# A change to a kernel

A Trainium2 kernel in raw Bass. Each change is traced through the code before it is run; then its result is given, and at the end why.

## The inputs

The reference program's inputs, by name, type and shape:

~~~text
x: float32 [12500, 128]
src: int32 [200000]
dst: int32 [200000]
edge_weight1: float32 [200000, 1]
L0_gnn_W1: float32 [256, 256]
L0_gnn_b1: float32 [256]
L0_gnn_W2: float32 [512, 128]
L0_gnn_b2: float32 [128]
L1_gnn_W_in: float32 [128, 128]
L1_gnn_b_in: float32 [128]
L1_gnn_Wq: float32 [2, 128, 128]
L1_gnn_bq: float32 [2, 128]
L1_gnn_Wk: float32 [2, 128, 128]
L1_gnn_bk: float32 [2, 128]
L1_gnn_Wv: float32 [2, 128, 128]
L1_gnn_bv: float32 [2, 128]
L1_gnn_We: float32 [2, 1, 128]
L1_gnn_Wskip: float32 [2, 128, 128]
L1_gnn_bskip: float32 [2, 128]
L1_gnn_Wbeta: float32 [2, 384, 1]
L1_gnn_bn_gamma: float32 [2, 128]
L1_gnn_bn_beta: float32 [2, 128]
~~~

## The kernel

This version passes the check below. Parts that the changes do not touch are left out, as marked.

~~~python
from contextlib import ExitStack, contextmanager
import concourse.bass as bass
from concourse import mybir
ALU = mybir.AluOpType
ACT = mybir.ActivationFunctionType
AX_X = mybir.AxisListType.X
F32 = mybir.dt.float32
I32 = mybir.dt.int32
P = 128
N = 12500
E = 200000
D = 128
# ... lines 13 to 18 left out
NB = -(-N // P)
NP = NB * P
CH = 32
GR = 4
KG = CH // GR
STEPS = -(-(-(-E // P) + NB - 1) // (P)) * P
# ... lines 25 to 27 left out
SJ = STEPS // P
HALVES = ((0, SJ // 2), (SJ // 2, SJ))
RW = 3 * P + 2
GB = 7
# ... lines 32 to 35 left out
MW = D + 1
RING = 2 * CH
# ... lines 38 to 40 left out
TILES = -(-E // (P * GR)) * GR
GROUPS = TILES // GR
RG = RING // GR
SB = RG * GR
LAPS, REST = divmod(GROUPS, 2 * RG)
EARLY = 8
ZEROED = 4
BEHIND = RG // 2
# ... lines 49 to 54 left out
assert REST < RG and SB * (2 * LAPS + 1) <= STEPS
COLS = 16
PERIOD = 2 * CH
SETS = 2
SET_LEN = COLS * PERIOD // GR
LAST_COL = tuple(-(-P * (q + 1) // COLS) - 1 for q in range(SETS))
MADE_AT = tuple(GR * (f + 2) for f in LAST_COL)
MADE_GAP = MADE_AT[1] - MADE_AT[0]
MADE_PLACES = 2 * SETS
SCALAR, VECTOR = 0, 1
# ... lines 65 to 75 stand in the diff
    for maker in makers:
        for q in range(SETS):
            if (tile - maker - MADE_AT[q]) % PERIOD == 0:
                return maker, q
# ... lines 80 to 88 stand in the diff
LAST_COLS = {-(-P * (k + 1) // COLS) - 1: k for k in range(MADE)}
TURN = 4
LOAD_AT = 3
TURNS = -(-NB // TURN)
def last_use_of(tile):
    return min(tile + NB, STEPS - 1) // GR + 1
def rows_landed(k, lap, makers, since):
    tiles = [(n * RG + k) * GR + i for n in range(lap + 1) for i in range(GR)]
    return sum(not is_made(tile, makers, since) for tile in tiles)
# ... lines 98 to 100 left out
        self.eng, self.sem, self.base, self.n = eng, sem, 0, 0
    def link(self, ins):
        self.n += 1
        ins.then_inc(self.sem, 1)
        self.eng.wait_ge(self.sem, self.base + self.n)
# ... lines 106 to 120 left out
def room(nc, phase):
    with ExitStack() as ctx:
        def sb(name, shape, dt=F32):
            return ctx.enter_context(nc.sbuf_tensor(f"{phase}_{name}", shape, dt))
        def psum(name, shape):
            return ctx.enter_context(nc.psum_tensor(f"{phase}_{name}", shape, F32))
        sems = []
        def sem(name):
            sems.append(nc.alloc_semaphore(f"{phase}_{name}"))
            return sems[-1]
# ... lines 131 to 137 left out
def declare(nc, t, ctx):
    def dram(name, shape, dt=F32):
        return nc.dram_tensor(name, shape, dt, kind="Internal").ap()
    def sb(name, shape, dt=F32):
        return ctx.enter_context(nc.sbuf_tensor(name, shape, dt))
    t.b_d = dram("block_of_step", [NC_, CH], I32)
    t.edge_d = dram("edge_records", [P, RK, STEPS])
    t.list_d = dram("tile_places_and_needs", [NC_, CH + KG], I32)
    t.place1_d = dram("place_of_step_in_first_pass", [STEPS], I32)
    t.place2_d = dram("place_of_step", [STEPS], I32)
    t.need_d = dram("tile_groups_for_step", [STEPS], I32)
    t.last_d = dram("step_groups_to_last_use", [STEPS], I32)
# ... lines 150 to 163 left out
    t.wq = sb("query_weights", [P, QW])
    t.bq = sb("query_bias", [P, QW])
    t.inv = sb("inverse_degree", [P, NB])
    t.lift = sb("softmax_shift", [P, NB])
    t.iota = sb("iota_row", [P, P])
    t.ident = sb("identity", [P, P])
    t.minus = sb("minus_partition", [P, 1])
# ... lines 171 to 177 stand in the diff
def setup_phase(nc, t, x, edge_rows, last_dst, src_cols):
    with room(nc, "setup") as (sb, psum, sem):
        norm = InputNorm(t, x, sb, sem)
        lastd = sb("lastd", [P, STEPS], I32)
        lastr = sb("lastr", [SJ, P], I32)
        tile = sb("tile", [P, STEPS])
# ... lines 184 to 191 left out
        ti = sb("ti", [P, SJ], I32)
# ... lines 193 to 197 left out
        tci = sb("tci", [SJ, P], I32)
        bi = sb("bi", [SJ, P], I32)
        tnext = sb("tnext", [SJ, P])
        tnext_i = sb("tnext_i", [SJ, P], I32)
        slot = sb("slot", [SJ, P], I32)
        need = sb("need", [SJ, P], I32)
        held = sb("held", [SJ, P], I32)
# ... lines 205 to 210 stand in the diff
        finf = sb("finf", [SJ, P])
        lastuse = sb("lastuse", [SJ, P], I32)
        rec = t.qreg[:, 0:SJ * RW].bitcast(I32).rearrange("p (j w) -> p j w", w=RW)
        pen = t.acc[:, 0:SJ * PW].rearrange("p (j w) -> p j w", w=PW)
        erec = t.acc[:, SJ * PW:SJ * PW + RK * STEPS].rearrange("p (k s) -> p k s", k=RK)
# ... lines 216 to 232 left out
        rows_in = [sem(f"rows_in{n}") for n in range(len(HALVES))]
# ... lines 234 to 237 left out
        with nc.Block() as block:
            @block.sync
            def _(sp):
                with nc.allow_non_contiguous_dma("small tables"):
# ... lines 242 to 247 left out
                    for table, rows_i in ((t.need_d, need), (t.last_d, lastuse),
                                          (t.b_d.rearrange("c b -> (c b)"), bi)):
                        sp.dma_start(table.rearrange(by_row, p=P), rows_i[:, :]).then_inc(tables_out, 16)
# ... lines 251 to 255 left out
                    for n, (lo, hi) in enumerate(HALVES):
# ... lines 257 to 269 left out
            def _(pool):
# ... lines 271 to 279 left out
                def gather(k):
                    for j in range(k * GR, k * GR + GR):
                        to = place_of(j, BY_VECTOR)
                        pool.indirect_dma_start(t.ring[:, to * MW:to * MW + D], None, t.h_d,
                                                bass.IndirectOffsetOnAxis(ap=t.ring_src[:, 0, j:j + 1],
# ... lines 285 to 291 left out
                for n, (lo, hi) in enumerate(HALVES):
                    for j in range(lo, hi):
                        pool.indirect_dma_start(rec[:, j, :], None, edge_rows,
                                                bass.IndirectOffsetOnAxis(ap=ti[:, j:j + 1], axis=0)).then_inc(rows_in[n], 16)
# ... lines 296 to 298 left out
            def _(dve):
                link = Chain(dve, chain_v).link
                dve.wait_ge(iotas, 7)
                link(dve.tensor_scalar(t.ident[:, :], t.iota[:, :], part[:, 0:1], None, ALU.is_equal))
                link(dve.tensor_scalar(t.minus[:, :], part[:, 0:1], -1.0, None, ALU.mult))
                link(dve.tensor_scalar(first[:, :], first[:, :], 0.0, None, ALU.max))
                def records(n):
# ... lines 306 to 308 left out
                    dve.wait_ge(rows_in[n], 16 * (hi - lo))
# ... lines 310 to 321 left out
                                           df[:, lo:hi, 0:1].to_broadcast(part_of), ALU.subtract))
                    dve.wait_ge(pen_zero, 3)
                    link(dve.tensor_tensor(pen[:, lo:hi, 2 * P + 1:3 * P + 1], df[:, lo:hi, :],
                                           df[:, lo:hi, P - 1:P].to_broadcast(part_of), ALU.subtract))
                    dve.tensor_scalar(pen[:, lo:hi, :], pen[:, lo:hi, :], 0.0, -BIG, ALU.not_equal, ALU.mult).then_inc(pen_ready, 1)
                def places():
# ... lines 328 to 333 stand in the diff
                            link(dve.tensor_scalar(apart[:, q, :], ring_f[:, :], float(ring_place),
                                                   float(base + q - ring_place), ALU.is_equal, ALU.mult))
                        for q in range(1, SETS):
                            link(dve.tensor_tensor(apart[:, 0, :], apart[:, 0, :], apart[:, q, :], ALU.add))
# ... lines 338 to 343 stand in the diff
                    if n < NG:
                        norm.front_vector(dve, n)
                    if n > 0:
                        norm.back_vector(dve, n - 1)
                dve.wait_ge(last_in, 32)
                link(dve.tensor_scalar(lastd[:, :], lastd[:, :], 7, None, ALU.arith_shift_right))
# ... lines 350 to 361 left out
                link(dve.tensor_scalar(b128[:, :], bf[:, :], float(P), None, ALU.mult))
                for j in range(SJ):
                    count(moved[:, 0, j:j + 1], j, P * j - NB, P * j + P - 1, svalm, ALU.is_equal)
                    count(moved[:, 1, j:j + 1], j, P * j + 1 - NB, P * j + P, sval, ALU.is_equal)
                link(dve.tensor_scalar(lastr[:, :], lastr[:, :], 7, None, ALU.arith_shift_right))
                link(dve.tensor_copy(finf[:, :], lastr[:, :]))
                link(dve.tensor_tensor(finf[:, :], finf[:, :], tval[:, :], ALU.add))
                link(dve.tensor_scalar(finf[:, :], finf[:, :], float(GR), None, ALU.add))
                link(dve.tensor_copy(lastuse[:, :], finf[:, :]))
                link(dve.tensor_scalar(lastuse[:, :], lastuse[:, :], GR.bit_length() - 1, None, ALU.arith_shift_right))
                dve.wait_ge(rows_turned, 1)
                link(dve.tensor_scalar(tcap[:, :], psR[0:SJ, 0:P], TILES - 1.0, None, ALU.min))
                link(dve.tensor_copy(tci[:, :], tcap[:, :]))
                link(dve.tensor_copy(bi[:, :], psR[0:SJ, P:2 * P]))
                link(dve.tensor_scalar(tnext[:, :], tcap[:, :], float(GR), None, ALU.add))
                link(dve.tensor_copy(tnext_i[:, :], tnext[:, :]))
                link(dve.tensor_scalar(need[:, :], tnext_i[:, :], GR.bit_length() - 1, None, ALU.arith_shift_right))
                link(dve.tensor_scalar(held[:, :], tci[:, :], HELD - 1, None, ALU.bitwise_and))
                link(dve.tensor_scalar(slot[:, :], tci[:, :], RING - 1, None, ALU.bitwise_and))
                dve.sem_inc(rows_ready, 1)
                places()
# ... lines 383 to 391 left out
                link(dve.tensor_tensor(contl[:, :], near[:, 0, :], ownd[:, 1, :], ALU.is_equal))
                link(dve.tensor_tensor(contr[:, :], near[:, 1, :], ownd[:, 0, :], ALU.is_equal))
                link(dve.tensor_tensor(one[:, :], ownd[:, 0, :], ownd[:, 1, :], ALU.is_equal))
# ... lines 395 to 403 left out
            def _(pe):
# ... lines 405 to 407 left out
                for n, (lo, hi) in enumerate(HALVES):
                    pe.wait_ge(rel_ready, n + 1)
                    for j in range(lo, hi):
                        if j >= 4:
                            pe.wait_ge(copied, j - 3)
                        for k, rows_f in enumerate((rel, wrow, dead)):
# ... lines 414 to 416 left out
            def _(act):
# ... lines 418 to 431 left out
def block_rows(table):
    return table.rearrange("(a p) f -> p a f", p=P)
def rows_of_turn(table, g):
    return block_rows(table)[:, bass.ds(g * GB, GB), :]
def sums_of_turn(t, g, width):
    return t.acc[:, bass.ds(g * (GB * width), GB * width)].rearrange("p (j w) -> p j w", w=width)
# ... lines 438 to 485 left out
def x_of_turn(t, n):
    return t.qreg[:, bass.ds(n * GN, GN)].rearrange("p (j d) -> p j d", d=D)
# ... lines 488 to 530 left out
class OwnHidden:
# ... lines 532 to 558 left out
    def scalar(self, act, turn):
        n, h, g = turn
        if not (isinstance(n, int) and n == 0):
# ... lines 562 to 571 left out
            act.dma_start(self.t.u_d.rearrange("c p n -> p c n")[:, :, bass.ds(m * SPAN, SPAN)],
# ... lines 573 to 576 left out
class OwnOutput:
# ... lines 578 to 607 left out
    def begin(self, act):
        self.load(act, (0, 0, 0))
        self.load(act, (1, 1, 0))
    def load(self, act, turn):
        n, h, g = turn
        act.dma_start(self.gb[:, h, :, :], self.t.g_d.rearrange("c p n -> p c n")[:, :, bass.ds(n * SPAN, SPAN)]).then_inc(self.g_in[h], 16)
    def scalar(self, act, turn):
        n, h, g = turn
        if not (isinstance(n, int) and n >= SPANS):
# ... lines 617 to 620 left out
            if not (isinstance(n, int) and n + 2 >= SPANS):
                self.load(act, (n + 2, h, g + 1))
            act.wait_ge(self.taken, n + 1)
            act.dma_start(block_rows(self.t.r_d)[:, bass.ds(n * 2, 2), :], self.out[:, h, :, :]).then_inc(self.stored[h], 16)
    def finish(self, act):
        for h in range(2):
            act.wait_ge(self.stored[h], 16 * len(range(h, SPANS, 2)))
def sage_edges(nc, t, table, src_cols, tag, own, weight, bias, keeps, edge_rows=None, x=None):
    with room(nc, tag) as (sb, psum, sem):
        own = own(t, weight, bias, sb, psum, sem)
# ... lines 631 to 641 stand in the diff
        begun = AHEAD if keeps else 0
        rel = sb("rel", [P, STEPS]) if keeps else None
        slot = sb("slot", [1, STEPS], I32)
        blk = sb("blk", [1, STEPS], I32)
        need = sb("need", [1, STEPS // EARLY], I32)
        lastuse = sb("lastuse", [1, GROUPS], I32)
# ... lines 648 to 654 left out
        ones_set, rel_in, slot_in, blk_in, need_in, last_in, go_p = (
            sem(k) for k in ("ones_set", "rel_in", "slot_in", "blk_in", "need_in", "last_in", "go_p"))
        src_in = t.ring_src_in if keeps else [sem(f"src_in{b}") for b in range(2)]
        gathered = t.ring_gathered if keeps else [sem(f"gathered{k}") for k in range(RG)]
        place_free, tiles_in, away_ready, sel_built, sel_ready, sums_ready, added, chain_v = (
            sem(k) for k in ("place_free", "tiles_in", "away_ready", "sel_built", "sel_ready", "sums_ready", "added", "chain_v"))
# ... lines 661 to 666 stand in the diff
        def gathers_into(n, j):
            tile = n * SB + j
            return None if is_made(tile, makers, since) else place_of(tile, makers)
        with nc.Block() as block:
            @block.sync
            def _(sp):
                def load_src(b, n):
                    sp.dma_start(src[:, b, :], src_cols[:, bass.ds(n * SB, SB)]).then_inc(src_in[b], 16)
# ... lines 675 to 683 stand in the diff
                            sp.wait_ge(sums_ready, last)
                            sp.sem_inc(place_free, 1)
                if not keeps:
                    load_src(0, 0)
                    load_src(1, 1)
                sp.sem_inc(place_free, RG)
# ... lines 690 to 693 left out
                sp.dma_start(slot[:, :], (t.place2_d if making else t.place1_d).rearrange("(a n) -> a n", a=1)).then_inc(slot_in, 16)
                sp.dma_start(blk[:, :], t.b_d.rearrange("(a c) b -> a (c b)", a=1)).then_inc(blk_in, 16)
                sp.dma_start(need[:, :], t.need_d.rearrange("(a g e) -> a g e", a=1, e=EARLY)[:, :, EARLY - 1],
                             allow_slow_non_contiguous=True).then_inc(need_in, 16)
                own.sync(sp)
                if keeps:
# ... lines 700 to 705 stand in the diff
                half_lap(1, False)
                load_src(1, 3)
                for g in range(1, LAPS - 1):
                    for b in range(2):
                        half_lap(g * 2 + b, False)
# ... lines 711 to 717 left out
            def _(pool):
                def gather(lap, k):
                    pool.wait_ge(place_free, lap * RG + k + 1)
                    pool.sem_inc(go_p, 1)
                    for i in range(GR):
                        j = k * GR + i
                        to = gathers_into(lap, j)
                        if to is not None:
                            pool.indirect_dma_start(
                                msg[:, to * MW:to * MW + D], None, table,
                                bass.IndirectOffsetOnAxis(ap=src[:, lap % 2, j:j + 1], axis=0)).then_inc(gathered[k], 16)
                for lap in range(2 * LAPS):
                    pool.wait_ge(src_in[lap % 2], 16 * (lap // 2) + 16)
                    for k in range(begun if lap == 0 else 0, RG):
# ... lines 732 to 736 left out
            def _(act):
                def load_cols(period, maker):
                    lo = made_tile(period * SETS, maker)
                    sets = edge_rows[lo:lo + MADE_AT[-1] - MADE_AT[0] + 1, P:2 * P]
                    act.dma_start(cols[:, makers.index(maker), period % 2, :].rearrange("a (q e) -> a q e", q=SETS),
                                  sets.rearrange("(a n) e -> a n e", a=1)[:, ::MADE_GAP, :]).then_inc(cols_in[maker][period % 2], 16)
                def load_vector_cols(k):
                    period = k // (PERIOD // GR) - 1
                    if k % (PERIOD // GR) == LOAD_AT and period * SETS >= since and (period + 2) * SETS < MADE:
                        act.wait_ge(cols_made[VECTOR], SETS * (period + 1) - since)
                        load_cols(period + 2, VECTOR)
                def make(k):
                    per = PERIOD // GR
                    if k >= MAKING:
                        return
                    period, at = divmod(k, per)
# ... lines 753 to 756 left out
                    nodes = [act.alloc_register(f"{tag}_node{k}_{i}") for i in range(COLS)]
                    act.load(nodes, cols[0:1, 0, period % 2, COLS * at:COLS * at + COLS])
                    for i, r in enumerate(nodes):
                        tile, e = divmod(k * COLS + i, P)
                        node = act.snap(r, donate=True, min_val=0, max_val=N - 1)
                        ins = act.activation(msgT[:, 0, tile % 2, e:e + 1], t.qreg[:, bass.ds(node, 1)], ACT.Copy)
                        if e == P - 1:
                            ins.then_inc(cols_made[0], 1)
                    if at == per - 1 and period + 2 < MAKING // per:
                        load_cols(period + 2, SCALAR)
                def entered(k):
# ... lines 768 to 771 left out
                    if tile >= MADE_PLACES:
                        act.wait_ge(sums_ready, last_use_of(made_tile(tile - MADE_PLACES, 0)))
                    to = place_of(made_tile(tile, SCALAR), makers)
                    act.activation(msg[:, to * MW:to * MW + D], psT[:, 0, 0:P], ACT.Copy).then_inc(tile_made[0], 1)
                def load_x(n):
                    if n == 0:
                        act.wait_ge(cols_made[0], MADE)
                        act.wait_ge(cols_made[1], MADE)
# ... lines 780 to 785 stand in the diff
                    if k % (EARLY // GR) == 0:
                        tiles = act.value_load(need[0:1, bass.ds(c * (CH // EARLY) + k * GR // EARLY, 1)],
                                               min_val=1, max_val=GROUPS)
                        act.wait_ge(tiles_in, tiles)
                    if keeps:
                        act.wait_ge(sel_built, KG * c + k + 1)
# ... lines 792 to 794 left out
                def build(c, h, g, k, used):
                    if used is not None:
                        act.wait_ge(sums_ready, KG * used + k + 1)
# ... lines 798 to 800 left out
                    for i in range(GR):
                        act.activation(sel[:, lo + i, :], t.iota[:, :], ACT.Abs,
                                       bias=rel[:, bass.ds(c * CH + (k * GR + i), 1)], scale=-1.0).then_inc(away_ready, 1)
# ... lines 804 to 806 left out
                    if k == KG - 1:
                        act.wait_ge(sel_built, KG * c + KG)
                        act.dma_start(t.sel_d[bass.ds(c, 1), :, :].rearrange("a p w -> p (a w)"),
# ... lines 810 to 818 left out
                def fetch(c, h, q, used):
                    half = CH // 2
                    if used is not None:
                        act.wait_ge(sums_ready, KG * used + (q + 1) * (KG // 2))
                    act.dma_start(sel[:, h * CH + q * half:h * CH + (q + 1) * half, :].rearrange("p s w -> p (s w)"),
                                  t.sel_d[bass.ds(c, 1), :, q * half * P:(q + 1) * half * P]
                                  .rearrange("a p w -> p (a w)")).then_inc(sel_in[h][q], 16)
                def following(c, h, g, k, used):
                    if keeps:
                        build(c, h, g, k, used)
                    elif k % (KG // 2) == KG // 2 - 1:
                        fetch(c, h, k // (KG // 2), used)
                def chunk(n, h, g, used):
                    for k in range(KG):
                        release(n, h, g, k)
                        following(n + 1, 1 - h, g + h, k, used)
                        if keeps and n + k > 0:
                            keep_turned(*divmod(n * KG + k - 1, KG))
# ... lines 837 to 851 left out
                for period in range(since // SETS, since // SETS + 2):
                    for maker in makers:
                        load_cols(period, maker)
# ... lines 855 to 862 left out
                for k in range(KG):
                    release(NC_ - 1, 1, PAIRS - 1, k)
                    if keeps:
                        keep_turned(*divmod((NC_ - 1) * KG + k - 1, KG))
# ... lines 867 to 875 left out
            def _(dve):
                chain = Chain(dve, chain_v)
                blocks = [dve.alloc_register(f"{tag}_block{i}") for i in range(CH // 2)]
                def zero(n):
                    lo, hi = n * ZEROED, min(n * ZEROED + ZEROED, NB)
                    if lo < hi:
                        chain.link(dve.memset(t.acc[:, lo * MW:hi * MW], 0.0))
                def nodes_of(k):
                    per = PERIOD // GR
                    if not since * P <= k * COLS < MADE * P:
                        return None
                    period, at = divmod(k, per)
                    if k * COLS == since * P:
                        dve.wait_ge(table_ready, TURNS)
                    if at == 0:
                        dve.wait_ge(cols_in[VECTOR][period % 2], 16 * ((period - since // SETS) // 2) + 16)
                    nodes = [dve.alloc_register(f"{tag}_vnode{k}_{i}") for i in range(COLS)]
                    dve.load(nodes, cols[0:1, makers.index(VECTOR), period % 2, COLS * at:COLS * at + COLS])
                    return nodes
                def make(k, nodes, lo, hi):
                    for i in range(lo, hi):
                        tile, e = divmod(k * COLS + i, P)
                        node = dve.snap(nodes[i], donate=True, min_val=0, max_val=N - 1)
                        ins = dve.tensor_copy(msgT[:, makers.index(VECTOR), tile % 2, e:e + 1], t.qreg[:, bass.ds(node, 1)])
                        if e == P - 1:
                            ins.then_inc(cols_made[1], 1)
                def entered(tile):
                    dve.wait_ge(tile_turned[VECTOR], tile + 1 - since)
                    if tile >= MADE_PLACES:
                        dve.wait_ge(sums_ready, last_use_of(made_tile(tile - MADE_PLACES, VECTOR)))
                    to = place_of(made_tile(tile, VECTOR), makers)
                    dve.tensor_copy(msg[:, to * MW:to * MW + D], psT[:, makers.index(VECTOR), 0:P]).then_inc(tile_made[1], 1)
# ... lines 908 to 911 left out
                def group(n, at):
                    zero(n)
                    nodes = nodes_of(n + 2)
                    dve.wait_ge(sums_ready, n + 1)
                    before = None
                    for i in range(GR):
                        if i == 0 and n > 0:
                            dve.wait_ge(added, n)
                        if before is not None:
                            chain.need(before)
                        acc = t.acc[:, bass.ds(at[(n * GR + i) % (CH // 2)] * MW, MW)]
                        ins = dve.tensor_tensor(acc, acc, ps[:, n % 2 * GR + i, 0:MW], ALU.add)
# ... lines 924 to 927 left out
                        if nodes is not None:
                            make(n + 2, nodes, COLS // GR * i, COLS // GR * i + COLS // GR)
# ... lines 930 to 934 left out
                dve.memset(msg[:, :].rearrange("p (s w) -> p s w", w=MW)[:, :, D:MW], 1.0).then_inc(ones_set, 1)
# ... lines 936 to 941 left out
                for n in range(STEPS // GR):
                    if n % (CH // 2 // GR) == 0:
                        dve.load(blocks, blk[0:1, n * GR:n * GR + CH // 2])
                        at = [dve.snap(r, min_val=0, max_val=NB - 1) for r in blocks]
# ... lines 946 to 948 left out
            def _(pe):
                slots = [pe.alloc_register(f"{tag}_slot{i}") for i in range(CH // 2)]
                pe.wait_ge(ones_set, 1)
                pe.wait_ge(slot_in, 16)
                def loaded(regs, tab, at, top):
                    pe.load(regs, tab[0:1, bass.ds(at, len(regs))])
                    return [pe.snap(r, min_val=0, max_val=top) for r in regs]
# ... lines 956 to 964 left out
                def turn_tile(tile, maker):
                    pe.wait_ge(cols_made[maker], tile + 1 - since)
                    if tile == since:
                        pe.wait_ge(table_ready, TURNS)
                    else:
                        pe.wait_ge(tile_made[maker], tile - since)
                    pe.transpose(psT[:, makers.index(maker), 0:P], msgT[:, makers.index(maker), tile % 2, :], t.ident[:, :]).then_inc(tile_turned[maker], 1)
                def chunk_sums(g, h):
                    c2 = g * 4 + 2 * h
                    for k in range(KG):
                        q = k // (KG // 2)
                        if k % (KG // 2) == 0:
                            at = loaded(slots, slot, (c2 + q) * (CH // 2), places - 1)
# ... lines 978 to 981 left out
                        for i in range(GR):
                            j = (k * GR + i) % (CH // 2)
                            last = pe.matmul(ps[:, m % 2 * GR + i, 0:MW], sel[:, h * CH + k * GR + i, :],
                                             msg[:, bass.ds(at[j] * MW, MW)], start=True, stop=True)
                        last.then_inc(sums_ready, 1)
# ... lines 987 to 995 left out
                        if m in last_cols:
                            for maker in makers:
                                turn_tile(last_cols[m], maker)
# ... lines 999 to 1011 left out
def sage_dense(nc, t, w1, w2):
    with room(nc, "sage_dense") as (sb, psum, sem):
# ... lines 1014 to 1030 left out
        def nodes(table, n):
            return table.rearrange("c p n -> p c n")[:, :, n * GN:(n + 1) * GN]
        with nc.Block() as block:
            @block.sync
            def _(sp):
                def load(n):
                    if n >= 2:
                        sp.wait_ge(both_ready, 2 * n - 2)
                    sp.dma_start(own[:, n % 2, :, :], nodes(t.u_d, n)).then_inc(own_in[n % 2], 16)
                sp.dma_start(w1s[:, :], w1[P:2 * P, :]).then_inc(w_in, 16)
                sp.dma_start(w2s[:, :, :], w2[HID:2 * HID, :].rearrange("(c k) o -> k c o", k=P)).then_inc(w_in, 16)
                load(0)
                load(1)
                for n in range(NG + 1):
                    if n + 2 < NG:
                        load(n + 2)
                    if n < NG:
                        sp.wait_ge(hid_ready, 2 * n + 2)
                        sp.dma_start(nodes(t.g_d, n), hid[:, n % 2, :, :]).then_inc(hid_out[n % 2], 16)
# ... lines 1050 to 1057 left out
            def _(dve):
                chain = Chain(dve, chain_v)
                def average(n):
                    a = t.acc[:, n * GB * MW:(n + 1) * GB * MW].rearrange("p (j w) -> p j w", w=MW)
# ... lines 1062 to 1082 left out
            def _(pe):
# ... lines 1084 to 1117 left out
            def _(act):
# ... lines 1119 to 1141 left out
SCALE = float(C) ** -0.5
KVW = 2 * D
QUADS = ((0, 2), (2, 4), (4, 6), (6, GB))
def project_weights(sp, t, w_in, ws, bs, web, a, layer):
    for w, b, lo, name in ((t.wq, t.bq, 0, "q"), (ws, bs, 0, "k"), (ws, bs, D, "v")):
# ... lines 1147 to 1149 left out
def edge_query_weights(dve, t, link, web, tmp):
    for w in (t.wq, t.bq):
        link(dve.tensor_tensor(tmp[:, :], w[:, 0:D], web[:, :], ALU.mult))
        link(dve.tensor_reduce(w[:, D:QW], tmp[:, :].rearrange("p (h c) -> p h c", h=HEADS), AX_X, ALU.add))
    return dve.tensor_scalar(t.bq[:, :], t.bq[:, :], SCALE, None, ALU.mult)
ROOT_BITS = float(0x5F3759DF)
ROOT_STEPS = 3
def output_project(nc, t, a):
    with room(nc, "output") as (sb, psum, sem):
# ... lines 1159 to 1175 left out
        half = sb("half", [P, 2, GB])
# ... lines 1177 to 1192 left out
        def z_of(n):
            return t.acc[:, n * GB * MW:(n + 1) * GB * MW].rearrange("p (j w) -> p j w", w=MW)[:, :, 0:D]
# ... lines 1195 to 1198 left out
        def per_block(table, n):
            return table[:, n * GB:(n + 1) * GB]
        with nc.Block() as block:
            @block.sync
            def _(sp):
                def load(n):
                    if n >= 3:
                        sp.wait_ge(z_ready, n - 2)
                        sp.wait_ge(exp_done, n - 2)
                    sp.dma_start(y[:, n % 3, :, :], block_rows(t.r_d)[:, n * GB:(n + 1) * GB, :]).then_inc(r_in[n % 3], 16)
                load(0)
                load(1)
# ... lines 1211 to 1214 left out
                load(2)
                for i in range(NG + 2):
# ... lines 1217 to 1219 left out
                    if i + 3 < NG:
                        load(i + 3)
# ... lines 1222 to 1234 left out
            def _(pool):
# ... lines 1236 to 1242 left out
                def root(n):
                    v, r, c = per_block(var, n), per_block(rstd, n), half[:, n % 2, :]
                    pool.wait_ge(var_ready, n + 1)
                    for _ in range(ROOT_STEPS):
# ... lines 1247 to 1262 left out
            def _(dve):
# ... lines 1264 to 1272 left out
                def moments(n):
# ... lines 1274 to 1283 left out
                    link(dve.tensor_copy(bits[:, :], per_block(var, n).bitcast(I32)))
                    dve.tensor_scalar(per_block(rstd, n).bitcast(I32), bits[:, :], -0.5, ROOT_BITS,
# ... lines 1286 to 1312 left out
            def _(pe):
# ... lines 1314 to 1351 left out
            def _(act):
# ... lines 1353 to 1404 left out
SELG = 4
# ... lines 1406 to 1429 left out
def conv_edges(nc, t, src_cols, tag):
    with room(nc, tag) as (sb, psum, sem):
        HR = HEADS * CH
# ... lines 1433 to 1459 left out
        node = sb("node", [HR, P])
# ... lines 1461 to 1480 left out
        below_ready, expo_ready, expo_turned, pv_ready, sums_ready, ps_used = (
            sem(k) for k in ("below_ready", "expo_ready", "expo_turned", "pv_ready", "sums_ready", "ps_used"))
# ... lines 1483 to 1493 left out
        with nc.Block() as block:
            @block.sync
            def _(sp):
# ... lines 1497 to 1513 left out
            def _(pool):
# ... lines 1515 to 1517 left out
                for g in range(GROUPS):
# ... lines 1519 to 1524 left out
                    for i in range(GR):
                        j = k * GR + i
                        pool.indirect_dma_start(
                            held[:, (g * GR + i) % HELD, :], None, t.kv_d,
                            bass.IndirectOffsetOnAxis(ap=src[:, lap % 2, j:j + 1], axis=0)).then_inc(gathered[g % HELD_GROUPS], 16)
# ... lines 1530 to 1533 left out
            def _(dve):
# ... lines 1535 to 1646 left out
                def stages(a, b):
                    c, h, g = b
                    before = [None]
                    def add(step, at):
                        j = step // PAIR
                        if step % PAIR == 0:
                            dve.wait_ge(sums_ready, KP * c + (j + 1 + 2 * KP))
# ... lines 1654 to 1705 left out
            def _(pe):
                pe.sem_inc(q_ready, SELG)
                pe.sem_inc(sums_ready, 2 * KP)
# ... lines 1709 to 1728 left out
                def sums(b, lo, hi):
                    c, h, g = b
                    for j in range(lo, hi):
# ... lines 1732 to 1740 left out
                        last.then_inc(sums_ready, 1)
                def stages(a, b, following):
# ... lines 1743 to 1756 left out
                    pe.matmul(psFac, node[:, :], facm[:, :], start=True, stop=True).then_inc(expo_turned, 1)
# ... lines 1758 to 1792 left out
            def _(act):
                def select(b, q):
# ... lines 1795 to 1798 left out
                    if n >= SELS:
                        act.wait_ge(sums_ready, 2 * (n + 2 - SELS) + 2 * KP)
# ... lines 1801 to 1803 left out
                def select_turned(a, q):
                    c, h, g = a
                    lo, hi = 2 * q, min(2 * q + 2, groups(a))
                    half = q % (SELG // 2)
                    act.wait_ge(q_ready, KG * c + 2 * q + SELG - 2)
                    act.dma_start(selT[:, 2 * half:2 * half + hi - lo, :].rearrange("p k w -> p (k w)"),
                                  t.selT_d[bass.ds(c, 1), :, lo * GR * P:hi * GR * P]
                                  .rearrange("a p w -> p (a w)")).then_inc(selT_in[half], 16)
# ... lines 1812 to 1831 left out
                def copy(a, k):
# ... lines 1833 to 1836 left out
                    if n >= PLACE_GROUPS:
                        act.wait_ge(sums_ready, 2 * KP + 2 * (n - PLACE_GROUPS) + 2)
# ... lines 1839 to 1915 left out
def conv_after(nc, t, layer, a, out):
    final = layer == LAYERS - 1
    with room(nc, f"after{layer}") as (sb, psum, sem):
# ... lines 1919 to 1970 left out
        with nc.Block() as block:
            @block.sync
            def _(sp):
                def load(n):
                    sp.dma_start(hT[:, columns(n)], t.hT_d[:, columns(n)]).then_inc(h_in[n], 16)
# ... lines 1976 to 2008 left out
            def _(dve):
# ... lines 2010 to 2086 left out
            def _(pool):
# ... lines 2088 to 2113 left out
            def _(pe):
# ... lines 2115 to 2174 left out
            def _(act):
# ... lines 2176 to 2264 left out
~~~

## The check

Each version is built for the chip and then run in the instruction-level simulator with its race detector on. The run must end, and the outputs must be finite and agree with the reference within bounds. A version can fail by a data race, a semaphore race, a deadlock, NaN or inf, wrong values, a read of memory that it has not written, or a refusal by the build. The simulator fills memory that was never written with NaN and refuses most reads of bytes that still belong to an earlier tile.

## Change 1, to the kernel above

~~~diff
--- before.py
+++ after.py
@@ -65,11 +65,21 @@
 BY_VECTOR, BY_BOTH = (VECTOR,), (SCALAR, VECTOR)
 FIRST_MADE = 4 * SETS
 TURN_AT = 4
+FETCH_PERIOD = 2 * PERIOD
+FETCH_TILE = MADE_AT[0] + 2 + PERIOD
+FETCH_ROWS = P * GR // FETCH_PERIOD
+FETCH_FROM = FETCH_TILE // GR - 1
+FETCHED = 1 + (E // P - 1 - FETCH_TILE - FETCH_PERIOD) // FETCH_PERIOD
 assert SET_LEN == SETS * P and all(MADE_AT[q] == MADE_AT[0] + q * MADE_GAP for q in range(SETS))
 MADE = SETS * (TILES // PERIOD)
 LAST_MADE = (MADE - 1) // SETS * PERIOD + MADE_AT[(MADE - 1) % SETS]
 assert MADE * P % COLS == 0 and LAST_MADE + VECTOR < E // P
 MAKING = MADE * P // COLS
+def fetched_tile(j):
+    return FETCH_TILE + (j + 1) * FETCH_PERIOD
+def fetch_place(j, makers):
+    return RING + len(makers) * MADE_PLACES + (j + 1) % 2
+FETCHED_TILES = {fetched_tile(j): j for j in range(FETCHED)}
 def made_tile(k, maker):
     return k // SETS * PERIOD + MADE_AT[k % SETS] + maker
 def maker_of(tile, makers):
@@ -80,9 +90,11 @@
     return None
 def is_made(tile, makers, since):
     at = maker_of(tile, makers)
-    return at is not None and made_tile(since, at[0]) <= tile <= LAST_MADE + at[0]
+    return tile in FETCHED_TILES or at is not None and made_tile(since, at[0]) <= tile <= LAST_MADE + at[0]
 def place_of(tile, makers):
     at = maker_of(tile, makers)
+    if tile % FETCH_PERIOD == FETCH_TILE:
+        return fetch_place(tile // FETCH_PERIOD - 1, makers)
     if at is None:
         return tile % RING
     return RING + (MADE_PLACES if at[0] == SCALAR else 0) + at[1] + SETS * (tile // PERIOD % 2)
@@ -171,7 +183,7 @@
 def declare_sums(nc, t, ctx):
     t.acc = ctx.enter_context(nc.sbuf_tensor("sums", [P, NB * AW], F32))
 def declare_ring(nc, t, ctx):
-    t.ring = ctx.enter_context(nc.sbuf_tensor("ring", [P, (RING + MADE_PLACES) * MW], F32))
+    t.ring = ctx.enter_context(nc.sbuf_tensor("ring", [P, (RING + MADE_PLACES + 2) * MW], F32))
     t.ring_src = ctx.enter_context(nc.sbuf_tensor("ring_src", [P, 2, SB], I32))
     t.ring_src_in = [nc.alloc_semaphore(f"ring_src_in{b}") for b in range(2)]
     t.ring_gathered = [nc.alloc_semaphore(f"ring_gathered{k}") for k in range(RG)]
@@ -205,6 +217,8 @@
         ring_f = sb("ring_f", [SJ, P])
         odd = sb("odd", [SJ, P], I32)
         odd_f = sb("odd_f", [SJ, P])
+        later = sb("later", [SJ, P])
+        fetch_at = sb("fetch_at", [SJ, P])
         apart = sb("apart", [SJ, SETS, P])
         place1 = sb("place1", [SJ, P], I32)
         place2 = sb("place2", [SJ, P], I32)
@@ -328,6 +342,15 @@
                     link(dve.tensor_copy(ring_f[:, :], slot[:, :]))
                     link(dve.tensor_scalar(odd[:, :], tci[:, :], PERIOD.bit_length() - 1, 1, ALU.arith_shift_right, ALU.bitwise_and))
                     link(dve.tensor_copy(odd_f[:, :], odd[:, :]))
+                    link(dve.tensor_scalar(odd[:, :], tci[:, :], FETCH_PERIOD.bit_length() - 1, 1, ALU.arith_shift_right,
+                                           ALU.bitwise_and))
+                    link(dve.tensor_copy(later[:, :], odd[:, :]))
+                    link(dve.tensor_scalar(fetch_at[:, :], ring_f[:, :], float(FETCH_TILE % RING), None, ALU.is_equal))
+                    link(dve.tensor_tensor(fetch_at[:, :], fetch_at[:, :], odd_f[:, :], ALU.mult))
+                    link(dve.tensor_tensor(later[:, :], later[:, :], fetch_at[:, :], ALU.mult))
+                    link(dve.scalar_tensor_tensor(later[:, :], fetch_at[:, :], float(RING + MADE_PLACES - FETCH_TILE % RING),
+                                                  later[:, :], ALU.mult, ALU.add))
+                    link(dve.tensor_tensor(ring_f[:, :], ring_f[:, :], later[:, :], ALU.add))
                     for maker, base, out in ((VECTOR, RING, place1), (SCALAR, RING + MADE_PLACES, place2)):
                         for q, at in enumerate(MADE_AT):
                             ring_place = (at + maker) % RING
@@ -338,6 +361,9 @@
                         link(dve.tensor_scalar(apart[:, 1, :], apart[:, 0, :], 0.0, float(SETS), ALU.is_gt, ALU.mult))
                         link(dve.tensor_tensor(apart[:, 1, :], apart[:, 1, :], odd_f[:, :], ALU.mult))
                         link(dve.tensor_tensor(apart[:, 0, :], apart[:, 0, :], apart[:, 1, :], ALU.add))
+                        if maker == SCALAR:
+                            link(dve.scalar_tensor_tensor(apart[:, 0, :], fetch_at[:, :], float(MADE_PLACES), apart[:, 0, :],
+                                                          ALU.mult, ALU.add))
                         link(dve.tensor_tensor(ring_f[:, :], ring_f[:, :], apart[:, 0, :], ALU.add))
                         dve.tensor_copy(out[:, :], ring_f[:, :]).then_inc(place2_ready, 1)
                 for n in range(NG + 1):
@@ -631,11 +657,12 @@
         making = not keeps
         makers, since = (BY_VECTOR, FIRST_MADE) if keeps else (BY_BOTH, 0)
         banks, turn_at = (1, TURN_AT) if keeps else (2, 0)
-        places = RING + len(makers) * MADE_PLACES
+        places = RING + len(makers) * MADE_PLACES + 2
         last_cols = {k: made for k, made in LAST_COLS.items() if made >= since}
         msg = t.ring if keeps else sb("msg", [P, places * MW])
         msgT = sb("msgT", [P, len(makers), 2, P])
         cols = sb("cols", [1, len(makers), 2, SET_LEN], I32)
+        fetch_nodes = [held_for[0:1, 0:P].bitcast(I32) for held_for in (t.wq, t.bq)]
         psT = psum("ps_turn", [P, banks, 512])
         sel = sb("sel", [P, RING, P])
         src = t.ring_src if keeps else sb("src", [P, 2, SB], I32)
@@ -661,6 +688,8 @@
         blocks_turned, x_in = (sem(k) for k in ("blocks_turned", "x_in"))
         table_ready = own.table_ready = sem("table_ready")
         h_in = [sem(f"h_in{half}") for half in range(2)]
+        nodes_in = [sem(f"nodes_in{b}") for b in range(2)]
+        rows_in = [sem(f"rows_in{b}") for b in range(2)]
         cols_made, tile_turned, tile_made = ([sem(f"{k}_by_{maker}") for maker in ("scalar", "vector")]
                                              for k in ("cols_made", "tile_turned", "tile_made"))
         cols_in = [[sem(f"cols_in_{maker}{b}") for b in range(2)] for maker in ("scalar", "vector")]
@@ -675,9 +704,30 @@
                 def landed(k, half):
                     sp.wait_ge(gathered[k], 16 * rows_landed(k, half, makers, since))
                     sp.sem_inc(tiles_in, 1)
+                def load_nodes(j):
+                    tile = fetched_tile(j)
+                    sp.dma_start(fetch_nodes[j % 2], edge_rows[tile:tile + 1, P:2 * P]).then_inc(nodes_in[j % 2], 16)
+                def fetch(q):
+                    j, at = divmod(q - FETCH_FROM, FETCH_PERIOD // GR)
+                    if not 0 <= j < FETCHED:
+                        return
+                    if at == 0:
+                        sp.wait_ge(nodes_in[j % 2], 16 * (j // 2) + 16)
+                        if j >= 1:
+                            sp.wait_ge(sums_ready, last_use_of(fetched_tile(j - 2)))
+                    nodes = [sp.alloc_register(f"{tag}_fetch{q}_{i}") for i in range(FETCH_ROWS)]
+                    sp.load(nodes, fetch_nodes[j % 2][0:1, at * FETCH_ROWS:at * FETCH_ROWS + FETCH_ROWS])
+                    to = fetch_place(j, makers)
+                    for i, r in enumerate(nodes):
+                        e = at * FETCH_ROWS + i
+                        node = sp.snap(r, donate=True, min_val=0, max_val=N - 1)
+                        sp.dma_start(msg[e:e + 1, to * MW:to * MW + D], table[bass.ds(node, 1), :]).then_inc(rows_in[j % 2], 16)
+                    if at == FETCH_PERIOD // GR - 1 and j + 2 < FETCHED:
+                        load_nodes(j + 2)
                 def half_lap(half, first):
                     for k in range(RG):
                         landed(k, half)
+                        fetch(half * RG + k)
                         if k >= BEHIND or not first:
                             last = sp.value_load(lastuse[0:1, bass.ds(half * RG + (k - BEHIND), 1)],
                                                  min_val=1, max_val=STEPS // GR)
@@ -700,6 +750,9 @@
                     for n in range(NG):
                         sp.dma_start(t.qreg[:, n * GN:(n + 1) * GN].rearrange("p (j d) -> p j d", d=D),
                                      block_rows(table)[:, n * GB:(n + 1) * GB, :]).then_inc(h_in[n // (NG // 2)], 16)
+                load_nodes(0)
+                load_nodes(1)
+                sp.wait_ge(ones_set, 1)
                 sp.wait_ge(last_in, 16)
                 half_lap(0, True)
                 load_src(0, 2)
@@ -780,6 +833,10 @@
                     act.dma_start(t.qreg[:, n * GN:(n + 1) * GN].rearrange("p (j d) -> p j d", d=D),
                                   block_rows(x)[:, n * GB:(n + 1) * GB, :]).then_inc(x_in, 16)
                 def release(c, h, g, k):
+                    tile = ((c * KG + k) // (FETCH_PERIOD // GR)) * FETCH_PERIOD + FETCH_TILE % FETCH_PERIOD
+                    if tile in FETCHED_TILES and tile // GR == c * KG + k:
+                        j = FETCHED_TILES[tile]
+                        act.wait_ge(rows_in[j % 2], 16 * P * (j // 2 + 1))
                     if (c * KG + k - 2) in last_cols:
                         for maker in makers:
                             act.wait_ge(tile_made[maker], last_cols[c * KG + k - 2] + 1 - since)
~~~

### Trace

1. Hunks in order.
   - Constants FETCH_*, `fetched_tile`, `fetch_place`, `FETCHED_TILES`.
   - `is_made` and `place_of` treat those tiles specially.
   - `t.ring` grows by two places.
   - Setup gets `later` and `fetch_at`, [SJ, P] each.
   - `places()` computes the new places and adds a SCALAR correction.
   - `sage_edges`: `places` +2, and `fetch_nodes` over row 0 of `t.wq` and `t.bq`.
   - Semaphores `nodes_in[2]`, `rows_in[2]`.
   - SP gets `load_nodes` and `fetch`, called in `half_lap` after `landed`.
   - SP start: two node loads and a wait on `ones_set`.
   - ACT `release` waits on `rows_in`.

2. Constants. NB = 98, STEPS = 1664, TILES = 1564, GROUPS = 391, RG = 16, LAPS = 12, REST = 7. MADE_AT = (36, 68), MADE_PLACES = 4. FETCH_PERIOD = 128, FETCH_TILE = 36 + 2 + 64 = 102, FETCH_ROWS = 4, FETCH_FROM = 24. FETCHED = 1 + (1562 - 1 - 102 - 128)//128 = 11. Fetched tiles are 230, 358, ..., 1510 for j = 0..10.

3. Do Python places and table places agree? `place_of(230)` gives j = 0, place RING + 4m + 1, with m the number of makers. Tile 102 gives j = -1 and place RING + 4m + 0; it is gathered, not fetched. In setup, `fetch_at` is slot == 38 times bit 6, and `later` becomes bit 7 + 30, so `ring_f` is 68 + bit 7. Tile 102 gives 68 and tile 230 gives 69. The values 68 and 69 match none of the maker slots 37, 5, 36, 4, so `apart` leaves them alone. The SCALAR pass adds 4, giving 72 and 73. All agree. `odd` is rewritten only after `odd_f` was copied, and each operation is linked.

4. Are the bytes in range? The `keeps` pass has 70 places and the ring is (64+4+2)*MW. The other pass has 74 in `msg`. The PE's `loaded(..., places - 1)` follows. The ones memset covers every place, and SP waits `ones_set` before any row DMA. Space grows by about 1 KiB in each `sage_edges` pass and by about 2 KiB in setup; the total cannot be formed from the printed lines.

5. Is a place overwritten while live? Tile 358 (j = 1) takes place 0 from tile 102, and `sp.wait_ge(sums_ready, last_use_of(fetched_tile(j - 2)))` names tile 102 at j = 1. At j = 2 it names tile 230. At j = 0 place 1 is fresh. That closes reuse.

6. Node tables: `load_nodes(j + 2)` comes after the last `sp.load` of table j. `nodes_in[j % 2]` counts 16*(j//2)+16 with one DMA per parity in flight. Whether `t.wq` holds something needed in this phase depends on lines left out; `project_weights`, which fills it, is defined with the later conv code.

7. `rows_in[j % 2]` rises by 16*128 per tile. The wait is 2048*(j//2+1). The increments of j + 2 begin only after `sums_ready` passed the use of tile j, so the two do not mix.

8. Where does ACT wait? In `release`, for step group s = c*KG + k, the tile is (s//32)*128 + 102, and the condition holds at s % 32 == 25. So for j = 0 s = 57, and for j = 10 s = 377 (1510//4). A tile T is used first at step T + its block number, never before step T, so the wait is early enough for the data.

9. When does SP issue those rows? `fetch(q)` runs for q = 24 + 32j to 55 + 32j. For j = 0 that is 24..55, for j = 10 it is 344..375, all below the 384 groups of 24 half laps. The last issue is q = s - 2.

10. The question is whether SP can reach q = s - 2 while ACT stands at step group s. In `half_lap`, iteration q does `landed`, `fetch(q)`, then `value_load(lastuse[q - BEHIND])` and `sp.wait_ge(sums_ready, last)`. So `fetch(s - 2)` comes after the wait of iteration s - 3, for group s - 3 - 8 = s - 11. From setup, `lastuse` is (block + tile + GR) >> 2. For group s - 11 the last tile is 4s - 41, so the wait is for s + floor((b - 37)/4), with b the block of that tile's last edge.

11. j = 0, s = 57: group 46, tile 187, b about 11 (98 blocks over 1563 tiles). The wait is 57 + floor(-26/4) = 50. Below 57, so SP proceeds and ACT is released.

12. Middle, j = 5, T = 870, s = 217: tile 827, b about 51. The wait is 217 + 3 = 220. ACT stands at `release` of 217, so if the PE needs that release, `sums_ready` is at most 217. SP waits for 220 before issuing the last rows of j = 5, and ACT waits for those rows. The crossing is at b = 41, about j = 4 (tile 699, b about 43 or 44, wait 186 against 185).

13. Does PE need `release` to go on? Lines 792 to 794 are left out, so a signal there is not assumed. The bound can be taken from printed code: `chunk` calls `release(n, ...)` and then `following(n + 1, ...)` on the same ACT stream. At s = 377 (c = 47, k = 1), ACT has called `following` for chunk 48 only at k = 0. So at most one group of chunk 48 has its `sel` built in the `keeps` pass (groups 0..384), and `sums_ready` reaches at most 385. SP at iteration 374 waits for group 366: tile 1467, b about 91 or 92, (1467 + 91 + 4)//4 = 390. 390 is out of reach of 385 while ACT is stopped, and the rows of `fetch(375)` are not issued.

14. Can another path free it? `sums_ready` rises only by `last.then_inc(sums_ready, 1)` on PE, one per group, as `dve.wait_ge(sums_ready, n + 1)` confirms with no offset. `rows_in` rises only from SP's row DMAs. ACT's `wait_ge` is in program order ahead of the next `build`. No path remains. The older wait, `tiles_in` against `need`, takes the tile really used by the step, so it lags by the block number; the new one is indexed by step as if step equalled tile, ignoring up to 97 blocks. The edges are ordered by destination up to block 97, so the late tiles have large b where the edges are spread about evenly over the blocks.

15. The other added waits: the `at == 0` wait for j = 10 is `last_use_of(1254)` = 1352//4 + 1 = 339, at q = 344. Step groups up to 338 lie before 377, so it closes without a cycle. `sp.wait_ge(ones_set, 1)` depends on DVE's opening memset, whose preceding lines 930 to 934 are left out.

16. Weighing: places, reuse and counts hold. The cycle between ACT in `release` (waiting on `rows_in`) and SP in `half_lap` (waiting on `sums_ready`) is certain in the first `sage_edges` pass, at the latest at tile 1510, probably near tile 742 or 870. A refusal for space remains possible but unsupported. The forecast is a deadlock.

Verdict before the run: it deadlocks (chance of passing: 4 in 100).

### Result

The version deadlocked.

~~~text
DeadlockException: Deadlock detected!
simulate(): machine quiescent with 5 timeline(s) still parked — deadlock:
  Core 0: SP waits for PE, PE waits for ACT, ACT waits for SP.
  Core 0: SP is stuck at I-6859 (EventSemaphore, just before kernel.py:719): first_sums_ready (Sem145) is 185 and must be >= 186. PE I-78887 (Matmult, kernel.py:1041) would add 1, but comes 8 instructions after I-78859, where PE is stuck; 230 more instructions would add to it.
  Core 0: PE is stuck at I-78859 (EventSemaphore, just before kernel.py:1041): first_sel_ready (Sem144) is 185 and must be >= 186. ACT I-22587 (EventSemaphore, just before kernel.py:859) would add 1, but comes 1 instruction after I-22586, where ACT is stuck; 230 more instructions would add to it.
  Core 0: ACT is stuck at I-22586 (EventSemaphore, just before kernel.py:859): first_rows_in0 (Sem155) is 6080 and must be >= 6144. SP I-6867 (DMACopy, kernel.py:724) would add 16, but comes 4 instructions after I-6859, where SP is stuck; 387 more instructions would add to it.
  Core 0: PL is stuck at I-16058 (EventSemaphore, just before kernel.py:779): first_place_free (Sem140) is 190 and must be >= 191. SP I-6859 (EventSemaphore, just before kernel.py:719) would add 1, but SP is stuck at it; 201 more instructions would add to it.
  Core 0: DVE is stuck at I-45001 (EventSemaphore, just before kernel.py:980): first_sums_ready (Sem145) is 185 and must be >= 186. PE I-78887 (Matmult, kernel.py:1041) would add 1, but comes 8 instructions after I-78859, where PE is stuck; 230 more instructions would add to it.
~~~

## Trying a fix

Steps 10 and 12 found this cycle. It closes at j = 4: ACT, at group 185, has `first_rows_in0` 6080 of 6144, missing the four rows of `fetch(183)`; SP, one iteration earlier, needs `first_sums_ready` 186. The wait belongs in `landed`, before `tiles_in`, which ACT consults through `need`.

~~~diff
--- before.py
+++ after.py
@@ -704,4 +704,8 @@
                 def landed(k, half):
                     sp.wait_ge(gathered[k], 16 * rows_landed(k, half, makers, since))
+                    for i in range(GR):
+                        j = FETCHED_TILES.get((half * RG + k) * GR + i)
+                        if j is not None:
+                            sp.wait_ge(rows_in[j % 2], 16 * P * (j // 2 + 1))
                     sp.sem_inc(tiles_in, 1)
                 def load_nodes(j):
@@ -834,8 +838,4 @@
                                   block_rows(x)[:, n * GB:(n + 1) * GB, :]).then_inc(x_in, 16)
                 def release(c, h, g, k):
-                    tile = ((c * KG + k) // (FETCH_PERIOD // GR)) * FETCH_PERIOD + FETCH_TILE % FETCH_PERIOD
-                    if tile in FETCHED_TILES and tile // GR == c * KG + k:
-                        j = FETCHED_TILES[tile]
-                        act.wait_ge(rows_in[j % 2], 16 * P * (j // 2 + 1))
                     if (c * KG + k - 2) in last_cols:
                         for maker in makers:
~~~

Tile fetched_tile(j) lies in group 57 + 32j, and its last rows are issued at iteration 55 + 32j, so SP waits only for DMAs already issued. ACT then passes once `tiles_in` covers the tile that a step really needs. The next tile on the same semaphore starts at iteration 88 + 32j, after the wait. The left-out last half laps and a later race that the deadlock hid remain risks; a pass is likely. Chance of passing: 84 in 100.

The patched version passed the check.

The run confirms that the patched version ends with right values and no race in the simulator, though it was not run on a chip. The patch cures the fault: each fetched row still lands before its matmul, by way of `tiles_in`. SP now holds back its later `place_free` increments and row DMAs until the tile's rows have landed. The printed code shows no other place to mend.

## Why change 1 failed

The deciding rule is this: a wait must not need an increment that is queued behind another wait which only work after the first wait can satisfy. Before the change ACT learned of gathered tiles only through `tiles_in`, which SP raises in `landed`, against `need`, which follows the tiles really used. A chip would hang too, since the Trainium skill's page "Debugging Trainium Hangs" lists unsatisfiable semaphore waits as a cause; that is not run.

The trace in hindsight. The forecast of a deadlock was right. Steps 10, 12 and 14 decided it and hold; step 12 placed the crossing at "about j = 4", where the run stopped.

Step 13 refused to guess at lines 792 to 794 and took the looser bound of 385 at tile 1510. The message settles that doubt: the increment of `first_sel_ready` comes right after the stuck wait, so the cycle already closes at the first crossing.

Step 6 on `t.wq` and step 15 on the lines before the ones memset rested on left-out lines; the patched version keeps both and passed. The space doubt of step 4 is settled, since the program was built.

To carry over. When a change adds a wait on one engine for work that another engine issues in a paced loop, compare both in the same index, here step or tile. Then check over all trips, the late ones too, that the issuer's earlier waits do not need what the new wait holds back.
